# A change to a kernel

A Trainium2 kernel in raw Bass. Each change is traced through the code before it is run; then its result is given, and at the end why.

## The inputs

The reference program's inputs, by name, type and shape:

~~~text
L0_attn_x: float32 [16, 256, 128]
L0_attn_Wq: float32 [128, 128]
L0_attn_bq: float32 [128]
L0_attn_Wk: float32 [128, 128]
L0_attn_bk: float32 [128]
L0_attn_Wv: float32 [128, 128]
L0_attn_bv: float32 [128]
L0_attn_Wo: float32 [128, 128]
L0_attn_bo: float32 [128]
L0_ffn_gate_w: float32 [32, 128]
L0_ffn_gate_bias: float32 [32]
L0_ffn_expert_gate: float32 [32, 64, 128]
L0_ffn_expert_up: float32 [32, 64, 128]
L0_ffn_expert_down: float32 [32, 128, 64]
L0_ffn_shared_gate: float32 [128, 128]
L0_ffn_shared_up: float32 [128, 128]
L0_ffn_shared_down: float32 [128, 128]
~~~

## The kernel

This version passes the check below. Parts that the changes do not touch are left out, as marked.

~~~python
import concourse.bass as bass
from concourse import mybir
from contextlib import ExitStack
TOKENS, DIM = 4096, 128
SEQ, HEADS, HEAD_DIM = 256, 16, 8
EXPERTS, INTER = 32, 64
EXPERT_GROUPS, TOP_K, TOP_GROUPS = 4, 8, 2
ROUTED_SCALING = 2.5
LN_EPS = 1e-5
GROUP = 512
GROUPS = TOKENS // GROUP
TILES = GROUP // 128
SEQS = GROUP // SEQ
CHUNK = 64
CHUNKS = SEQ // CHUNK
QUADS = HEADS // 4
BLOCKS = EXPERTS * INTER // 128 + 1
ROUTED = BLOCKS - 1
PIECES = 4
PIECE = ROUTED // PIECES
SLOTS = BLOCKS
LAG = 4
RING = 4
EARLY_BLOCKS = 9
EARLY_COLS, LATE_COLS = slice(0, 128 * EARLY_BLOCKS), slice(128 * EARLY_BLOCKS, 128 * BLOCKS)
WARM = {"x1": 6, "x1T": 2, "up": 1, "weight": 4, "den": 3, "between": 2}
HALVES = (slice(0, GROUP // 2), slice(GROUP // 2, GROUP))
OUT_SLOTS = (7, 8)
FIRST_BLOCKS = (slice(0, 1), slice(1, 2), slice(2, 4))
POOL_LOWS = (9, 10, 11)
VECTOR_LOWS = BLOCKS - len(POOL_LOWS)
CONST_COLS = {"ident": 128, "block": 128, "tri": 64, "ones": 32, "lower": 16, "head": 4, "spread": 256}
def attention_moe_kernel(nc, xT_d, x_d, attn_w_d, attn_cols_d, bo_d, gate_bias_d,
                         up_d, down_d, const_d, out_d):
    F32, F32R = mybir.dt.float32, mybir.dt.float32r
    ALU = mybir.AluOpType
    ACT = mybir.ActivationFunctionType
    AX = mybir.AxisListType
    ctx = ExitStack()
    with ctx:
        def sb(name, shape, dt=F32):
            return ctx.enter_context(nc.sbuf_tensor(name, shape, dt))
        def sem(name):
            return ctx.enter_context(nc.semaphore(name))
# ... lines 45 to 90 left out
        NE = TILES * EXPERTS
        NG = TILES * EXPERT_GROUPS
# ... lines 93 to 101 left out
        weight_wide = sb("weight_wide", [128, 2 * PIECE, GROUP])
        units = [sb(f"units{i}", [128, GROUP]) for i in range(RING)]
# ... lines 104 to 114 left out
        weight_d = nc.dram_tensor("weight_d", (2, EXPERTS, GROUP), F32).ap()
        banks = [ctx.enter_context(nc.psum_tensor(f"bank{i}", [128, 512], F32)) for i in range(8)]
# ... lines 117 to 122 left out
        def score_bank(m, i):
            return (mid_banks + up_banks + [y_bank] + mid_banks)[i] if m == 0 else ([o_bank, work_bank] + mid_banks)[i % QUADS]
        def spread_banks(m):
            return (work_bank, y_bank) if m == 0 else mid_banks
# ... lines 127 to 134 left out
        gate_loaded, up_loaded, down_loaded, gate_split, up_split, down_split, setup_chain = (
            sem(n) for n in ("gate_loaded", "up_loaded", "down_loaded", "gate_split", "up_split", "down_split", "setup_chain"))
        bias_mm, bias_done, xT_loaded, q_proj = (sem(n) for n in ("bias_mm", "bias_done", "xT_loaded", "q_proj"))
        wqk_split, xT_hi_done, xT_lo_done = (sem(n) for n in ("wqk_split", "xT_hi_done", "xT_lo_done"))
        q_exp, k_proj, k_exp, q_masked, first_masked = (
            sem(n) for n in ("q_exp", "k_proj", "k_exp", "q_masked", "first_masked"))
        v_proj, v_copied, v_spread, kT_turned = (sem(n) for n in ("v_proj", "v_copied", "v_spread", "kT_turned"))
        kT_copied, kv_ready, kv_odd_ready, kv_copied, k_scanned = (
            sem(n) for n in ("kT_copied", "kv_ready", "kv_odd_ready", "kv_copied", "k_scanned"))
        qk_sum_done, scores_ready, probs_done, o_ready = (sem(n) for n in ("qk_sum_done", "scores_ready", "probs_done", "o_ready"))
        den_ready, den_copied, inv_done, inv_turned = (sem(n) for n in ("den_ready", "den_copied", "inv_done", "inv_turned"))
        inv_copied, attn_done, proj_ready, x_tok_loaded = (sem(n) for n in ("inv_copied", "attn_done", "proj_ready", "x_tok_loaded"))
        x_bias_done, resid_done, ln_chain, var1_done = (sem(n) for n in ("x_bias_done", "resid_done", "ln_chain", "var1_done"))
        rstd1_done, x1_done, x1_turned, x1T_copied = (sem(n) for n in ("rstd1_done", "x1_done", "x1_turned", "x1T_copied"))
        x1_hi_done, x1_lo_done, gate_ready, gate_exp, exp_turned = (
            sem(n) for n in ("x1_hi_done", "x1_lo_done", "gate_ready", "gate_exp", "exp_turned"))
        route_chain, weight_done, weight_turned, weightT_copied = (sem(n) for n in ("route_chain", "weight_done", "weight_turned", "weightT_copied"))
        weight_written, g_ready, u_ready, silu_done = (sem(n) for n in ("weight_written", "g_ready", "u_ready", "silu_done"))
        gated_done, hidden_done, down_done, y_copied = (sem(n) for n in ("gated_done", "hidden_done", "down_done", "y_copied"))
        hidden_hi_done, hidden_lo_done, pool_lo_done = (sem(n) for n in ("hidden_hi_done", "hidden_lo_done", "pool_lo_done"))
        y_turned, resid2_done, ln2_chain, var2_done = (sem(n) for n in ("y_turned", "resid2_done", "ln2_chain", "var2_done"))
        rstd2_done, neg_mean2_done, shift2_done = (sem(n) for n in ("rstd2_done", "neg_mean2_done", "shift2_done"))
        out_done, out_stored, last_done = (sem(n) for n in ("out_done", "out_stored", "last_done"))
        wide_loaded = [sem(f"wide_loaded{p}") for p in range(PIECES)]
        first_loaded = [sem(f"first_loaded{i}") for i in range(len(FIRST_BLOCKS))]
        def loads_of(p, groups):
            return 32 * (groups - 1 if p == 0 and groups > 0 else groups)
        def reached(count):
            return max(count, 0)
        def vector_lows(n):
            return n + 1 - sum(i <= n for i in POOL_LOWS)
        def ready_blocks(n, g):
            if g == 0 and n in (1, 2, 3):
                return ((), (0,), (1, 2))[n - 1]
            return (n - 1,) if n >= 1 else ()
        def block_at(n, g):
            return n if g < GROUPS - 1 else (n + 1) % BLOCKS
        def place(n, g):
            return (BLOCKS * g + n) % RING
        def schedule(slot):
            def steps(g, *slots, ffn=False, mid=False, front=False, tail=False):
                for n in slots:
                    slot(n, g, g % 2, ffn=ffn, mid=mid, front=front, tail=tail)
            steps(-2, *range(5, SLOTS), front=True)
            steps(-1, *range(7), mid=True)
            steps(-1, 5, 10, front=True)
            steps(-1, *range(7, 14), mid=True)
            steps(-1, 11, 12, 13, front=True)
            steps(0, 0, ffn=True)
            steps(-1, 14, front=True)
            steps(0, 1, ffn=True)
            steps(-1, 14, 16, mid=True)
            steps(0, 2, ffn=True)
            steps(-1, 15, 16, front=True)
            steps(0, 0, 1, 2, mid=True)
            steps(0, *range(3, SLOTS), ffn=True, mid=True, front=True)
            for g in range(1, GROUPS + 1):
                steps(g, *range(SLOTS), ffn=g < GROUPS, mid=g < GROUPS - 1, front=g < GROUPS - 2, tail=True)
        block = ctx.enter_context(nc.Block())
        @block.sync
        def _(sp):
            sp.dma_start(attn_w[:, :], attn_w_d).then_inc(w_attn_loaded, 16)
            sp.dma_start(attn_cols[:, :], attn_cols_d).then_inc(w_attn_loaded, 16)
            def slot(n, g, u, ffn, mid, front, tail):
                m, f = g + 1, g + 2
                if front and f > 0 and n == 5:
                    at = f * GROUP
                    sp.wait_ge(v_proj, reached(SEQS * f))
                    sp.sem_inc(apart, 1)
                    sp.dma_start(xT[:, :], xT_d[:, at:at + GROUP]).then_inc(xT_loaded, 16)
                if front and f > 0 and n == 12:
                    load_rows(f)
                    if f == 1:
                        sp.wait_ge(up_loaded, 16)
                        sp.sem_inc(apart, 1)
                        sp.dma_start(down_raw, down_d).then_inc(down_loaded, 16)
                if g == -2 and n == 5:
                    sp.dma_start(const[:, :], const_d).then_inc(const_loaded, 16)
                    sp.dma_start(row_bias[:, :], bo_d.partition_broadcast(128)).then_inc(const_loaded, 16)
                    sp.dma_start(gate_bias[:, :], gate_bias_d.partition_broadcast(128)).then_inc(const_loaded, 16)
                    load_rows(0)
                    sp.dma_start(gate_raw, up_d[:, 0:BLOCKS * 128]).then_inc(gate_loaded, 16)
                    sp.dma_start(up_raw, up_d[:, BLOCKS * 128:2 * BLOCKS * 128]).then_inc(up_loaded, 16)
                if g == GROUPS and n == 8:
                    for h, (done, count) in enumerate(((last_done, 1), (out_done, 2 * GROUPS - 1))):
                        tiles, at = slice(2 - 2 * h, 4 - 2 * h), (GROUPS - 1) * GROUP + 256 * (1 - h)
                        sp.wait_ge(done, count)
                        sp.sem_inc(apart, 1)
                        sp.dma_start(out_d[at:at + 256, :].rearrange("(a p) c -> p a c", p=128),
                                     out_sb[:, tiles, :]).then_inc(out_stored, 16)
                if tail and n == 8 and g < GROUPS:
                    t = g - 1
                    at = t * GROUP
                    sp.wait_ge(out_done, reached(2 * (t + 1)))
                    sp.sem_inc(apart, 1)
                    sp.dma_start(out_d[at:at + GROUP, :].rearrange("(a p) c -> p a c", p=128),
                                 out_sb[:, :, :]).then_inc(out_stored, 16)
                late = (5, 9) if g < GROUPS - 1 else (4, 7)
                if ffn and n in late:
                    load_wide(2 + late.index(n), g, u)
                if mid and n == 14:
                    for p in range(PIECES):
                        sp.wait_ge(wide_loaded[p], loads_of(p, m))
                        sp.sem_inc(apart, 1)
                    sp.wait_ge(weightT_copied, reached(m + 1))
                    sp.sem_inc(apart, 1)
                    sp.dma_start(weight_d[1 - u], weightT[:, :]).then_inc(weight_written, 16)
                if mid and n == 16:
                    if m == 0:
                        load_first()
                    else:
                        load_wide(0, m, 1 - u)
                if ffn and n == 2:
                    load_wide(1, g, u)
            def load_rows(m):
                sp.wait_ge(x_bias_done, reached(m))
                sp.sem_inc(apart, 1)
                sp.dma_start(x_tok[:, :, :], x_d[m * GROUP:(m + 1) * GROUP, :].rearrange("(a p) c -> p a c", p=128)
                             ).then_inc(x_tok_loaded, 16)
            def load_first():
                sp.wait_ge(weight_written, 16)
                sp.sem_inc(apart, 1)
                sp.wait_ge(gate_split, 3)
                sp.sem_inc(apart, 1)
                src = weight_d[0].rearrange("(b e) t -> e b t", e=2)
                for i, blocks in enumerate(FIRST_BLOCKS):
                    for e in range(2):
                        sp.dma_start(weight_wide[64 * e:64 * e + 64, blocks, :],
                                     src[e, blocks, :].partition_broadcast(64)).then_inc(first_loaded[i], 16)
            def load_wide(p, g, u):
                sp.wait_ge(weight_written, reached(16 * (g + 1)))
                sp.sem_inc(apart, 1)
                if g == 0:
                    sp.wait_ge(gate_split, 3)
                    sp.sem_inc(apart, 1)
                sp.wait_ge(hidden_done, reached(ROUTED * g + (1 if p == 1 else PIECE * (p - 1))))
                sp.sem_inc(apart, 1)
                src = weight_d[u].rearrange("(b e) t -> e b t", e=2)
                for e in range(2):
                    sp.dma_start(weight_wide[64 * e:64 * e + 64, PIECE * (p % 2):PIECE * (p % 2 + 1), :],
                                 src[e, PIECE * p:PIECE * (p + 1), :].partition_broadcast(64)
                                 ).then_inc(wide_loaded[p], 16)
            schedule(slot)
            sp.wait_ge(out_stored, 16 * (GROUPS + 1))
        @block.tensor
        def _(pe):
            def mm(out, lhsT, rhs, start=True, stop=True, **k):
                return nc.tensor.matmul(out, lhsT, rhs, start=start, stop=stop, **k)
            pe.wait_ge(setup_chain, 2)
            for _ in range(4):
                mm(y_bank[:, 0:256], unread[:, 0:128], unread[:, 128:384])
            pe.wait_ge(w_attn_loaded, 32)
            def up(n, g, u):
                if n == 0:
                    pe.wait_ge(x1_hi_done, reached(g + 1))
                    pe.wait_ge(x1_lo_done, reached(g + 1))
                if g == 0 and n in (0, EARLY_BLOCKS):
                    pe.wait_ge(gate_split, 2 if n == 0 else 3)
                    pe.wait_ge(up_split, 2 if n == 0 else 3)
                cols = slice(128 * block_at(n, g), 128 * block_at(n, g) + 128)
                for k, hi, lo, ready in ((2 * n, gate_hi, gate_lo, g_ready), (2 * n + 1, up_hi, up_lo, u_ready)):
                    before = k - 3
                    if before < 0:
                        before = {0: 2 * BLOCKS - 1, 1: 2 * BLOCKS - 3, 2: 2 * BLOCKS - 2}[k]
                        base = BLOCKS * (g - 1)
                    else:
                        base = BLOCKS * g
                    if before % 2:
                        pe.wait_ge(gated_done, reached(base + before // 2 + 1))
                    else:
                        pe.wait_ge(silu_done, reached(base + before // 2 + 1))
                    out = up_banks[k % 3][:, :]
                    mm(out, hi[:, cols], x1_hi[u][:, :], stop=False)
                    mm(out, hi[:, cols], x1_lo[u][:, :], start=False, stop=False)
                    mm(out, lo[:, cols], x1_hi[u][:, :], start=False).then_inc(ready, 1)
            def down(n, g):
                if n in POOL_LOWS:
                    pe.wait_ge(pool_lo_done, reached(len(POOL_LOWS) * g + POOL_LOWS.index(n) + 1))
                else:
                    pe.wait_ge(hidden_lo_done, reached(VECTOR_LOWS * g + vector_lows(n)))
                if g == 0 and n == 0:
                    pe.wait_ge(down_split, 2)
                if n == 0:
                    pe.wait_ge(y_copied, reached(g))
                cols, h = slice(128 * block_at(n, g), 128 * block_at(n, g) + 128), place(n, g)
                mm(y_bank[:, :], down_hi[:, cols], hidden_hi[h][:, :], start=n == 0, stop=False)
                mm(y_bank[:, :], down_hi[:, cols], hidden_lo[h][:, :], start=False, stop=False)
                mm(y_bank[:, :], down_lo[:, cols], hidden_hi[h][:, :], start=False, stop=n == BLOCKS - 1
                   ).then_inc(down_done, 1)
            def keep_warm(count):
                for _ in range(count):
                    mm(y_bank[:, 0:256], wqT, attn_w[:, 0:256])
            def scores(m, b, quads):
                for c in range(CHUNKS):
                    t = slice(b * SEQ + c * CHUNK, b * SEQ + (c + 1) * CHUNK)
                    for half in range(2):
                        for q in quads:
                            rows = slice(32 * q, 32 * q + 32)
                            last = mm(score_bank(m, QUADS * b + q)[64 * half:64 * half + 64, 128 * c:128 * c + 128],
                                      kT[rows, t], q_heads[rows, half:4:2, t])
                            if c == CHUNKS - 1 and half == 1:
                                last.then_inc(scores_ready, 1)
            def between_chunks(m, b):
                if b == 0:
                    pe.wait_ge(k_exp, reached(m + 1))
                    pe.wait_ge(q_exp, reached(m + 1))
                    pe.wait_ge(kv_copied, reached(SEQS * (m + 1)))
                    if m > 0:
                        pe.wait_ge(probs_done, SEQS * QUADS * m + QUADS + 1)
                for c in range(CHUNKS - 1):
                    t = slice(b * SEQ + (c + 1) * CHUNK, (b + 1) * SEQ)
                    mm(o_bank[:, t], kv_blocks[:, b, c, :], qT[:, t], start=c == 0, stop=False,
                       skip_group_check=True)
# ... lines 348 to 359 left out
            def projection(f, bank, w, cols):
                if f < 2:
                    return mm(bank[:, :], w, xT[:, :])
                mm(bank[:, :], wqk_hi[:, cols], xT_hi[:, :], stop=False)
                mm(bank[:, :], wqk_hi[:, cols], xT_lo[:, :], start=False, stop=False)
                return mm(bank[:, :], wqk_lo[:, cols], xT_hi[:, :], start=False)
            def turn_exponentials(m):
                pe.wait_ge(gate_exp, reached(m + 1))
                nc.tensor.transpose(exp_neg, exp_negT[:, :], ident).then_inc(exp_turned, 1)
            def slot(n, g, u, ffn, mid, front, tail):
                m, f = g + 1, g + 2
                if tail and n == 0:
                    down(BLOCKS - LAG, g - 1)
                if ffn and g == 0 and n in (1, 2):
                    keep_warm(WARM["up"])
                if ffn:
                    up(n, g, u)
                if tail and 0 < n < LAG:
                    down(BLOCKS - LAG + n, g - 1)
                if mid and n == 10:
                    if m == 0:
                        keep_warm(WARM["x1T"])
                    pe.wait_ge(x1T_copied, reached(m + 1))
                    pe.wait_ge(x1_done, reached(m + 1))
                    for i in range(TILES):
                        last = mm(mid_banks[0][EXPERTS * i:EXPERTS * (i + 1), 0:128],
                                  gate_wT, x1T[:, 128 * i:128 * i + 128])
                    last.then_inc(gate_ready, 1)
                if ffn and n >= LAG:
                    down(n - LAG, g)
                if mid and not front and n == (10 if m == 0 else 11):
                    turn_exponentials(m)
                if tail and n == 4:
                    t = g - 1
                    pe.wait_ge(kv_copied, reached(SEQS * min(t + 3, GROUPS)))
                    pe.wait_ge(y_copied, reached(t + 1))
                    if mid:
                        pe.wait_ge(probs_done, SEQS * QUADS * m + QUADS + 2)
                    for i in range(TILES):
                        if t == GROUPS - 1 and i == TILES // 2:
                            pe.wait_ge(y_copied, GROUPS + 1)
                        bank = o_bank if t == GROUPS - 1 and i >= TILES // 2 else work_bank
                        last = nc.tensor.transpose(bank[:, 128 * i:128 * i + 128],
                                                   yT[:, 128 * i:128 * i + 128], ident)
                        if i == TILES - 1 or t == GROUPS - 1 and i == TILES // 2 - 1:
                            last.then_inc(y_turned, 1)
                if mid and n == 0:
# ... lines 407 to 430 left out
                if mid and n == 3:
                    between_chunks(m, 1)
                if mid and n == (3 if m == 0 else 4):
                    pe.wait_ge(inv_done, reached(m + 1))
                    pe.wait_ge(probs_done, reached(SEQS * QUADS * m + (6 if m == 0 else SEQS * QUADS)))
                    for i in range(2):
                        for half in range(2):
# ... lines 438 to 440 left out
                            if i == 1:
                                last.then_inc(inv_turned, 1)
                if mid and n == 3:
                    within_chunks(m, 1)
                if mid and n == 6:
                    pe.wait_ge(attn_done, reached(m + 1))
                    for i in range(TILES):
                        last = mm(mid_banks[0][:, 128 * i:128 * i + 128], attnT[:, 128 * i:128 * i + 128], woT)
                    last.then_inc(proj_ready, 1)
                if mid and n == 9:
                    if m == 0:
                        keep_warm(WARM["x1"])
                    pe.wait_ge(x1_done, reached(m + 1))
                    pe.wait_ge(inv_copied, reached(m + 1))
                    for i in range(TILES):
                        last = nc.tensor.transpose(mid_banks[1][:, 128 * i:128 * i + 128],
                                                   x1[1 - u][:, i, :], ident)
                    last.then_inc(x1_turned, 1)
                if front and n == 10:
# ... lines 460 to 497 left out
                if front and n == 14:
                    pe.wait_ge(v_copied, reached(SEQS * (f + 1)))
                    pe.wait_ge(kT_copied, reached(SEQS * (f + 1)))
                    for b, c in ((0, 0), (0, 1), (0, 2), (1, 1), (1, 0), (1, 2)):
                        rows, i = slice(64 * (c % 2), 64 * (c % 2) + 64), 2 * b + c // 2
                        at = 128 * b if c % 2 else SEQ * b + 64 * c
                        last = mm(seq_banks[c % 2][:, at:at + 128], k_tok[rows, i, :], v_tok[rows, i, :])
                        if (b, c) in ((1, 1), (1, 2)):
                            last.then_inc(kv_ready if c == 2 else kv_odd_ready, 1)
                if mid and n == 14:
                    if m == 0:
                        keep_warm(WARM["weight"])
                    pe.wait_ge(weight_done, reached(m + 1))
                    pe.wait_ge(x1_hi_done, reached(m + 1))
                    for i in range(TILES):
                        last = nc.tensor.transpose(mid_banks[1][0:EXPERTS, 128 * i:128 * i + 128],
                                                   weight[:, EXPERTS * i:EXPERTS * (i + 1)], ident)
                    last.then_inc(weight_turned, 1)
                if front and n == 16:
                    if f == 0:
                        pe.wait_ge(bias_done, 1)
                        pe.wait_ge(first_masked, 1)
                    else:
                        pe.wait_ge(kv_copied, SEQS * (f + 1))
                        pe.wait_ge(weightT_copied, f)
# ... lines 523 to 530 left out
        def _(act):
# ... lines 532 to 535 left out
            def masked_queries(f, *heads):
                act.wait_ge(q_exp, reached(f + 1))
                act.wait_ge(const_loaded, 48)
                for j in heads:
                    last = nc.scalar.activation(q_heads[:, j, :], qT[:, :], ACT.Copy, scale=in_quad[:, j:j + 1])
                if 3 in heads:
                    last.then_inc(q_masked, 1)
            def high_part(n, g):
                if block_at(n, g) == 0:
                    act.wait_ge(gated_done, reached(BLOCKS * g + n + 1))
                else:
                    act.wait_ge(hidden_done, reached(ROUTED * g + block_at(n, g)))
                act.wait_ge(down_done, reached(BLOCKS * g + n - RING + 1))
                nc.scalar.activation(hidden_hi[place(n, g)][:, :], units[place(n, g)][:, :], ACT.Copy
                                     ).then_inc(hidden_hi_done, 1)
            def slot(n, g, u, ffn, mid, front, tail):
                m, f = g + 1, g + 2
                if tail and n == 4:
                    t = g - 1
                    act.wait_ge(down_done, reached(BLOCKS * (t + 1)))
                    act.wait_ge(y_turned, reached(t))
                    for c in (HALVES if t == GROUPS - 1 else (slice(0, GROUP),)):
                        nc.scalar.activation(yT[:, c], y_bank[:, c], ACT.Copy).then_inc(y_copied, 1)
                if ffn:
                    act.wait_ge(g_ready, reached(BLOCKS * g + n + 1))
                    in_group, before = divmod(BLOCKS * g + n - RING, BLOCKS)
                    if before in POOL_LOWS:
                        act.wait_ge(pool_lo_done, reached(len(POOL_LOWS) * in_group + POOL_LOWS.index(before) + 1))
                    else:
                        act.wait_ge(hidden_lo_done, reached(VECTOR_LOWS * in_group + vector_lows(before)))
                    nc.scalar.activation(units[place(n, g)][:, :], up_banks[2 * n % 3][:, :], ACT.Silu
                                         ).then_inc(silu_done, 1)
                if mid and n == 4:
                    act.wait_ge(inv_turned, reached(2 * (m + 1)))
                    act.wait_ge(attn_done, reached(m))
                    for half in range(2):
                        last = nc.scalar.activation(inv_denT[:, 256 * half:256 * half + 256],
                                                    spread_banks(m)[half][:, 0:256], ACT.Copy)
                    last.then_inc(inv_copied, 1)
                if mid and n == 9:
                    act.wait_ge(x1_turned, reached(m + 1))
                    act.wait_ge(gate_ready, reached(m))
                    act.wait_ge(x1_lo_done, reached(m))
                    nc.scalar.activation(x1T[:, :], mid_banks[1][:, :], ACT.Copy).then_inc(x1T_copied, 1)
                    act.wait_ge(u_ready, reached(BLOCKS * (m - 1) + 1))
                    nc.scalar.activation(x1_hi[1 - u][:, :], mid_banks[1][:, :], ACT.Copy
                                         ).then_inc(x1_hi_done, 1)
                if mid and n == 10:
                    act.wait_ge(gate_ready, reached(m + 1))
                    act.wait_ge(exp_turned, reached(m))
                    nc.scalar.activation(exp_negT[:, :], mid_banks[0][:, 0:NE], ACT.Exp, scale=-1.0
                                         ).then_inc(gate_exp, 1)
                if front and n == 10:
                    act.wait_ge(k_proj, reached(f + 1))
                    act.wait_ge(o_ready, reached(f))
                    act.wait_ge(kT_turned, reached(SEQS * f))
                    act.wait_ge(k_scanned, reached(SEQS * f))
# ... lines 593 to 622 left out
                    for half in range(2):
                        for odd in range(2):
                            rows, dims = slice(64 * half, 64 * half + 64), slice(HEAD_DIM * half, HEAD_DIM * (half + 1))
                            first = (b * CHUNKS + 2 * odd) * QUADS
                            last = nc.scalar.activation(
                                v_pair[rows, first:first + 2 * QUADS, 0:4:3, dims],
                                v_tok[64 * odd:64 * odd + 64, 2 * b:2 * b + 2, :].rearrange(
                                    "p i (q j d) -> p (i q) j d", j=2, d=16)[:, :, :, dims], ACT.Copy)
                    last.then_inc(v_spread, 1)
                if mid and n == 14:
                    act.wait_ge(weight_turned, reached(m + 1))
                    act.wait_ge(weight_written, reached(16 * m))
                    nc.scalar.activation(weightT[:, :], mid_banks[1][0:EXPERTS, :], ACT.Copy
                                         ).then_inc(weightT_copied, 1)
                if tail and n == 0:
                    high_part(BLOCKS - 1, g - 1)
                if mid and n == 0:
                    act.wait_ge(den_ready, reached(m + 1))
                    act.wait_ge(inv_done, reached(m))
                    nc.scalar.activation(den_cols[:, :], work_bank[:, 0:128], ACT.Copy).then_inc(den_copied, 1)
                if ffn:
                    for b in ready_blocks(n, g):
                        high_part(b, g)
                if tail and n in OUT_SLOTS and (g < GROUPS or n == OUT_SLOTS[0]):
                    t = g - 1
                    act.wait_ge(shift2_done, reached(t + 1))
# ... lines 649 to 670 left out
        def _(dve):
            V = nc.vector
# ... lines 673 to 677 left out
            def rows_bias():
                dve.wait_ge(const_loaded, 48)
                dve.wait_ge(bias_mm, 1)
                V.tensor_tensor(row_bias[:, :], mid_banks[0][:, 0:DIM], row_bias[:, :], ALU.add
                                ).then_inc(bias_done, 1)
            def low_part(n, g):
                dve.wait_ge(hidden_hi_done, reached(BLOCKS * g + n + 1))
                V.tensor_tensor(hidden_lo[place(n, g)][:, :], units[place(n, g)][:, :],
                                hidden_hi[place(n, g)][:, :].bitcast(F32), ALU.subtract).then_inc(hidden_lo_done, 1)
            def masked_probs(m, pair):
                for i in (2 * pair, 2 * pair + 1):
                    b, q = divmod(i, QUADS)
                    dve.wait_ge(scores_ready, reached(SEQS * QUADS * m + i + 1))
                    if i == 0:
                        dve.wait_ge(o_ready, reached(m))
                    V.tensor_tensor(probs[:, b, q, :, :, :].rearrange("p c j s -> p (c j) s"),
                                    score_bank(m, i)[:, :].rearrange("p (c s) -> p c s", s=CHUNK),
                                    tri.unsqueeze(1).to_broadcast([128, 2 * CHUNKS, CHUNK]), ALU.mult
                                    ).then_inc(probs_done, 1)
            NORM_LINKS = 2
            def norm_stats(rows, st, mv, var, chain, base, done):
                for i in range(TILES):
                    last = V.bn_stats(st[:, i, :], rows[:, i, :])
                last.then_inc(chain, 1)
                dve.wait_ge(chain, reached(base + 1))
                dve.sem_inc(apart, 1)
                for i in range(TILES):
                    last = V.bn_aggr(mv[:, i, :], st[:, i, :])
                last.then_inc(chain, 1)
                dve.wait_ge(chain, reached(base + NORM_LINKS))
                V.tensor_scalar(var[:, :], mv[:, :, 1], LN_EPS, None, ALU.add).then_inc(done, 1)
            def normalise(dst, rows, mv, rstd, done):
                for i in range(TILES):
                    last = V.tensor_scalar(dst[:, i, :], rows[:, i, :], mv[:, i, 0:1], rstd[:, i:i + 1],
                                           ALU.subtract, ALU.mult)
                last.then_inc(done, 1)
            ROUTE_LINKS = 15
            def by_tile(a):
                return a.rearrange("p (a e) -> p a e", a=TILES)
            def by_group(a):
                return a.rearrange("p (k e) -> p k e", k=NG)
            def linked(ins, m, number):
                ins.then_inc(route_chain, 1)
                dve.wait_ge(route_chain, reached(ROUTE_LINKS * m + number))
                dve.sem_inc(apart, 1)
            def expert_scores(m):
                dve.wait_ge(exp_turned, reached(m + 1))
                linked(V.tensor_scalar(exp_neg, exp_neg, 1.0, None, ALU.add), m, 1)
                linked(V.reciprocal(score, exp_neg), m, 2)
                linked(V.tensor_tensor(by_tile(choice[:, :]), by_tile(score),
                                       gate_bias[:, :].unsqueeze(1).to_broadcast([128, TILES, EXPERTS]), ALU.add), m, 3)
            def group_tops(m):
                for k in range(NG):
                    last = V.max(top_of_group[:, k, :], by_group(choice[:, :])[:, k, :])
                linked(last, m, 4)
            def masked_experts(m):
                V.tensor_reduce(group_score, top_of_group[:, :, 0:2], AX.X, ALU.add)
                linked(V.tensor_reduce(own_score[:, :], top_of_group[:, :, 0:2], AX.X, ALU.add), m, 5)
                own = own_score[:, :].unsqueeze(2).to_broadcast([128, NG, EXPERT_GROUPS])
                other = group_score.rearrange("p (a h) -> p a h", a=TILES).unsqueeze(2).to_broadcast(
                    [128, TILES, EXPERT_GROUPS, EXPERT_GROUPS])
                own4 = own.rearrange("p (a h) k -> p a h k", a=TILES)
                four = lambda a: a.rearrange("p (a h) k -> p a h k", a=TILES)
                greater, equal = ahead[:, :, 0, :], ahead[:, :, 1, :]
                V.tensor_tensor(four(greater), other, own4, ALU.is_gt)
                linked(V.tensor_tensor(four(equal), other, own4, ALU.is_equal), m, 6)
                linked(V.tensor_tensor(four(equal), four(equal),
                                       lower.rearrange("p (h k) -> p h k", k=EXPERT_GROUPS).unsqueeze(1).to_broadcast(
                                           [128, TILES, EXPERT_GROUPS, EXPERT_GROUPS]), ALU.mult), m, 7)
                linked(V.tensor_reduce(group_rank, ahead[:, :, :, :].rearrange("p k t h -> p k (t h)"),
                                       AX.X, ALU.add), m, 8)
                linked(V.scalar_tensor_tensor(
                    by_group(masked[:, :]), group_rank.unsqueeze(2).to_broadcast([128, NG, EXPERTS // EXPERT_GROUPS]),
                    float(TOP_GROUPS), by_group(choice[:, :]), ALU.is_lt, ALU.mult), m, 9)
            def expert_weights(m):
                for i in range(TILES):
                    last = V.max(top_vals[:, i, :], by_tile(masked[:, :])[:, i, :])
                linked(last, m, 10)
                for i in range(TILES):
                    last = V.match_replace(out=by_tile(replaced[:, :])[:, i, :], in_to_replace=top_vals[:, i, :],
                                           in_values=by_tile(masked[:, :])[:, i, :], imm_value=-3.0e38)
                linked(last, m, 11)
                dve.wait_ge(weight_turned, reached(m))
                linked(V.scalar_tensor_tensor(weight[:, :], replaced[:, :], -2.0e38, score, ALU.is_lt, ALU.mult), m, 12)
                linked(V.tensor_reduce(weight_sum, by_tile(weight[:, :]), AX.X, ALU.add), m, 13)
                linked(V.tensor_scalar(weight_sum, weight_sum, 1e-20, 1.0 / ROUTED_SCALING,
                                       ALU.add, ALU.mult), m, 14)
                linked(V.reciprocal(weight_sum, weight_sum), m, 15)
                V.tensor_tensor(by_tile(weight[:, :]), by_tile(weight[:, :]),
                                weight_sum.unsqueeze(2).to_broadcast([128, TILES, EXPERTS]), ALU.mult
                                ).then_inc(weight_done, 1)
            def masked_states(f):
                dve.wait_ge(o_ready, reached(f))
                dve.wait_ge(kv_odd_ready, reached(f + 1))
                V.tensor_tensor(kv_blocks[:, :, 1, :],
                                seq_banks[1][:, 0:SEQS * 128].rearrange("p (b d) -> p b d", d=128),
                                block_mask.unsqueeze(1).to_broadcast([128, SEQS, 128]), ALU.mult
                                ).then_inc(kv_copied, 1)
                dve.wait_ge(kv_ready, reached(f + 1))
                V.tensor_tensor(kv_blocks[:, :, 0:3:2, :],
                                seq_banks[0][:, :].rearrange("p (b c d) -> p b c d", b=SEQS, d=128),
                                block_mask.unsqueeze(1).unsqueeze(1).to_broadcast([128, SEQS, 2, 128]), ALU.mult
                                ).then_inc(kv_copied, 1)
            def k_totals(f):
                dve.wait_ge(k_exp, reached(f + 1))
                dve.wait_ge(den_ready, reached(f))
                for b in range(SEQS):
                    k = kT[:, b * SEQ:(b + 1) * SEQ]
                    V.tensor_tensor_scan(k_sum[:, b * SEQ:(b + 1) * SEQ], k, k if f < 2 else route[:, 0:SEQ], 0.0, ALU.add, ALU.bypass
                                         ).then_inc(k_scanned, 1)
            def low_parts(n, g, ffn, tail):
                if tail and n == 0:
                    low_part(BLOCKS - 1, g - 1)
                if ffn:
                    for b in ready_blocks(n, g):
                        if b not in POOL_LOWS:
                            low_part(b, g)
            def last_rows(t, u):
# ... lines 796 to 814 left out
                V.tensor_scalar(var2[:, :], mean_var2[:, :, 1], LN_EPS, None, ALU.add).then_inc(var2_done, 1)
                V.tensor_scalar(neg_mean2[:, :], mean_var2[:, :, 0], -1.0, None, ALU.mult).then_inc(neg_mean2_done, 1)
                dve.wait_ge(rstd2_done, t + 1)
                for i in (2, 3):
                    last = V.tensor_scalar(out_sb[:, i, :], out_sb[:, i, :], mean_var2[:, i, 0:1], rstd2[:, i:i + 1],
                                           ALU.subtract, ALU.mult)
                last.then_inc(last_done, 1)
            def slot(n, g, u, ffn, mid, front, tail):
                m, f = g + 1, g + 2
                if ffn and g == 0 and n == 0:
                    masked_states(1)
                if ffn:
                    dve.wait_ge(u_ready, reached(BLOCKS * g + n + 1))
                    dve.wait_ge(silu_done, reached(BLOCKS * g + n + 1))
                    V.tensor_tensor(units[place(n, g)][:, :], up_banks[(2 * n + 1) % 3][:, :], units[place(n, g)][:, :], ALU.mult
                                    ).then_inc(gated_done, 1)
                if mid and n < 3:
                    masked_probs(m, 1 + n)
                if mid and n == (0 if m == 0 else 2):
                    dve.wait_ge(den_copied, reached(m + 1))
                    dve.wait_ge(inv_turned, reached(2 * m))
                    V.reciprocal(inv_den[:, :], den_cols[:, :]).then_inc(inv_done, 1)
                if tail and n == 4 and g < GROUPS:
                    t = g - 1
                    dve.wait_ge(y_turned, reached(t + 1))
                    dve.wait_ge(out_stored, reached(16 * t))
# ... lines 841 to 846 left out
                    norm_stats(out_sb, stats2, mean_var2, var2, ln2_chain, NORM_LINKS * t, var2_done)
                    V.tensor_scalar(neg_mean2[:, :], mean_var2[:, :, 0], -1.0, None, ALU.mult).then_inc(neg_mean2_done, 1)
                if g == GROUPS and n == 4:
                    last_rows(g - 1, 1 - u)
                if mid and n == 5:
                    dve.wait_ge(o_ready, reached(m + 1))
                    dve.wait_ge(inv_copied, reached(m + 1))
                    dve.wait_ge(proj_ready, reached(m))
                    V.tensor_tensor(attnT[:, :], o_bank[:, :], inv_denT[:, :], ALU.mult).then_inc(attn_done, 1)
                if mid and n == 6:
                    dve.wait_ge(proj_ready, reached(m + 1))
# ... lines 858 to 874 left out
                if front and f == 0 and n == 14:
                    rows_bias()
                    dve.wait_ge(q_exp, 1)
                    for j in range(2):
                        last = V.tensor_scalar(q_heads[:, j, :], qT[:, :], in_quad[:, j:j + 1], None, ALU.mult)
                    last.then_inc(first_masked, 1)
                if front and f == 0 and n == 15:
                    masked_states(f)
                if front and n == 16:
                    masked_probs(f, 0)
                if mid and n == 10:
                    expert_scores(m)
                    group_tops(m)
                if mid and n == 11:
                    masked_experts(m)
                if mid and n == 12:
                    expert_weights(m)
                low_parts(n, g, ffn, tail)
            schedule(slot)
        @block.gpsimd
        def _(pool):
            G = nc.gpsimd
            G.memset(v_pair[:, :, :, :], 0.0).then_inc(zeroed, 1)
            def rows_and_bias(m):
                pool.wait_ge(x_tok_loaded, reached(16 * (m + 1)))
                pool.wait_ge(resid_done, reached(m))
                pool.wait_ge(bias_done, 1)
                G.tensor_tensor(x_bias[:, :, :], x_tok[:, :, :],
                                row_bias[:, :].unsqueeze(1).to_broadcast([128, TILES, DIM]), ALU.add
                                ).then_inc(x_bias_done, 1)
            def weight_lows(low, raw, high, split, cols):
                pool.wait_ge(split, 1)
                G.tensor_tensor(low[:, cols], raw[:, cols], high[:, cols].bitcast(F32), ALU.subtract
                                ).then_inc(split, 1)
            def q_times_totals(f):
                pool.wait_ge(k_scanned, reached(SEQS * (f + 1)))
                pool.wait_ge(q_exp, reached(f + 1))
                G.tensor_tensor(k_sum[:, :], k_sum[:, :], qT[:, :], ALU.mult).then_inc(qk_sum_done, 1)
            def slot(n, g, u, ffn, mid, front, tail):
                m, f = g + 1, g + 2
                if ffn and block_at(n, g) > 0:
                    w = block_at(n, g) - 1
                    if g == 0 and w in (0, 1, 2):
                        pool.wait_ge(first_loaded[w], 32)
                    elif w % PIECE == 0:
                        pool.wait_ge(wide_loaded[w // PIECE], loads_of(w // PIECE, g + 1))
                    pool.wait_ge(gated_done, reached(BLOCKS * g + n + 1))
                    G.tensor_tensor(units[place(n, g)][:, :], units[place(n, g)][:, :],
                                    weight_wide[:, w % (2 * PIECE), :], ALU.mult
                                    ).then_inc(hidden_done, 1)
                if mid and m > 0 and n == 3:
                    rows_and_bias(m)
# ... lines 927 to 931 left out
                if tail and n == 5:
                    t = g - 1
                    pool.wait_ge(rstd2_done, reached(t + 1))
                    pool.wait_ge(neg_mean2_done, reached(t + 1))
                    G.tensor_tensor(shift2[:, :], neg_mean2[:, :], rstd2[:, :], ALU.mult).then_inc(shift2_done, 1)
                if mid and n == 6:
                    pool.wait_ge(setup_chain, 2)
                    pool.wait_ge(var1_done, reached(m + 1))
                    pool.wait_ge(x1_done, reached(m))
                    G.tensor_tensor(rstd1[:, :], var1[:, :], neg_half[:, :], ALU.pow).then_inc(rstd1_done, 1)
                if g == 0 and n == 7:
                    pool.wait_ge(wqk_split, 1)
                    G.tensor_tensor(wqk_lo[:, :], attn_w[:, 0:2 * DIM], wqk_hi[:, :].bitcast(F32), ALU.subtract
                                    ).then_inc(wqk_split, 1)
                if front and f > 1 and n == 8:
                    pool.wait_ge(xT_hi_done, f - 1)
                    G.tensor_tensor(xT_lo[:, :], xT[:, :], xT_hi[:, :].bitcast(F32), ALU.subtract).then_inc(xT_lo_done, 1)
                if mid and n == 9:
                    pool.wait_ge(x1T_copied, reached(m + 1))
                    pool.wait_ge(x1_hi_done, reached(m + 1))
                    pool.wait_ge(u_ready, reached(BLOCKS * (m - 1) + 1))
                    G.tensor_tensor(x1_lo[1 - u][:, :], x1T[:, :], x1_hi[1 - u][:, :].bitcast(F32), ALU.subtract
                                    ).then_inc(x1_lo_done, 1)
                if front and f != 1 and n == 15:
                    q_times_totals(f)
                if mid and m == 0 and n == 13:
                    q_times_totals(1)
                if ffn and n - 1 in POOL_LOWS:
                    pool.wait_ge(hidden_hi_done, reached(BLOCKS * g + n))
                    b = place(n - 1, g)
                    G.tensor_tensor(hidden_lo[b][:, :], units[b][:, :], hidden_hi[b][:, :].bitcast(F32), ALU.subtract
                                    ).then_inc(pool_lo_done, 1)
                if g == -2 and n == 16:
# ... lines 965 to 989 left out
def kernel(**inputs):
# ... lines 991 to 995 left out
    def up_layout(routed, shared):
        return np.concatenate([shared, routed.reshape(EXPERTS * INTER, DIM)], axis=0).T
    def down_layout(routed, shared):
        rows = np.concatenate([shared.T, routed.transpose(0, 2, 1).reshape(EXPERTS * INTER, DIM)], axis=0)
        return rows.reshape(BLOCKS, 128, DIM).transpose(1, 0, 2).reshape(128, BLOCKS * DIM)
# ... lines 1001 to 1016 left out
    args = [nc.dram_tensor(k, v.shape, F32, kind="ExternalInput").ap() for k, v in arrays.items()]
    out = nc.dram_tensor("out_dram", (TOKENS, DIM), F32, kind="ExternalOutput").ap()
# ... lines 1019 to 1022 left out
~~~

## The check

Each version is built for the chip and then run in the instruction-level simulator with its race detector on. The run must end, and the outputs must be finite and agree with the reference within bounds. A version can fail by a data race, a semaphore race, a deadlock, NaN or inf, wrong values, a read of memory that it has not written, or a refusal by the build. The simulator fills memory that was never written with NaN and refuses most reads of bytes that still belong to an earlier tile. The race detector takes semaphore waits and drains, with what follows from them, as order. Queue order serves between TensorE's matmuls and transposes, except in the row-tile case below; on another engine it does not order a compute instruction's write after an earlier compute instruction's read, whatever the distance. It also counts as data races, when nothing orders them, two engines on one PSUM bank and 32-partition quadrant, reads included; two matmuls from different row tiles of one tiling mode into one bank and quadrant; and two Pool instructions in which different Q7 cores both read or both write the same 16 partitions, the cores being counted from each operand's start partition. A wait on an engine's compute instruction covers its earlier compute instructions. Most reads of SBUF or PSUM bytes last written under another tensor's name are refused, padding included.

## Change 1, to the kernel above

~~~diff
--- before.py
+++ after.py
@@ -155,6 +155,7 @@
         y_turned, resid2_done, ln2_chain, var2_done = (sem(n) for n in ("y_turned", "resid2_done", "ln2_chain", "var2_done"))
         rstd2_done, neg_mean2_done, shift2_done = (sem(n) for n in ("rstd2_done", "neg_mean2_done", "shift2_done"))
         out_done, out_stored, last_done = (sem(n) for n in ("out_done", "out_stored", "last_done"))
+        last_hidden_done = sem("last_hidden_done")
         wide_loaded = [sem(f"wide_loaded{p}") for p in range(PIECES)]
         first_loaded = [sem(f"first_loaded{i}") for i in range(len(FIRST_BLOCKS))]
         def loads_of(p, groups):
@@ -169,6 +170,10 @@
             return (n - 1,) if n >= 1 else ()
         def block_at(n, g):
             return n if g < GROUPS - 1 else (n + 1) % BLOCKS
+        def turned_at(m):
+            return 9 if m < GROUPS - 1 else 8
+        def weights_at(m):
+            return 14 if m < GROUPS - 1 else 15
         def place(n, g):
             return (BLOCKS * g + n) % RING
         def schedule(slot):
@@ -244,7 +249,9 @@
                         load_first()
                     else:
                         load_wide(0, m, 1 - u)
-                if ffn and n == 2:
+                    if m == GROUPS - 1:
+                        load_wide(1, m, 1 - u)
+                if ffn and n == 2 and g < GROUPS - 1:
                     load_wide(1, g, u)
             def load_rows(m):
                 sp.wait_ge(x_bias_done, reached(m))
@@ -267,7 +274,7 @@
                 if g == 0:
                     sp.wait_ge(gate_split, 3)
                     sp.sem_inc(apart, 1)
-                sp.wait_ge(hidden_done, reached(ROUTED * g + (1 if p == 1 else PIECE * (p - 1))))
+                sp.wait_ge(hidden_done, reached(ROUTED * g + (1 if p == 1 and g < GROUPS - 1 else PIECE * (p - 1))))
                 sp.sem_inc(apart, 1)
                 src = weight_d[u].rearrange("(b e) t -> e b t", e=2)
                 for e in range(2):
@@ -376,7 +383,7 @@
                     up(n, g, u)
                 if tail and 0 < n < LAG:
                     down(BLOCKS - LAG + n, g - 1)
-                if mid and n == 10:
+                if mid and n == turned_at(m) + 1:
                     if m == 0:
                         keep_warm(WARM["x1T"])
                     pe.wait_ge(x1T_copied, reached(m + 1))
@@ -387,7 +394,7 @@
                     last.then_inc(gate_ready, 1)
                 if ffn and n >= LAG:
                     down(n - LAG, g)
-                if mid and not front and n == (10 if m == 0 else 11):
+                if mid and not front and n == 10:
                     turn_exponentials(m)
                 if tail and n == 4:
                     t = g - 1
@@ -447,7 +454,7 @@
                     for i in range(TILES):
                         last = mm(mid_banks[0][:, 128 * i:128 * i + 128], attnT[:, 128 * i:128 * i + 128], woT)
                     last.then_inc(proj_ready, 1)
-                if mid and n == 9:
+                if mid and n == turned_at(m):
                     if m == 0:
                         keep_warm(WARM["x1"])
                     pe.wait_ge(x1_done, reached(m + 1))
@@ -504,7 +511,7 @@
                         last = mm(seq_banks[c % 2][:, at:at + 128], k_tok[rows, i, :], v_tok[rows, i, :])
                         if (b, c) in ((1, 1), (1, 2)):
                             last.then_inc(kv_ready if c == 2 else kv_odd_ready, 1)
-                if mid and n == 14:
+                if mid and n == weights_at(m):
                     if m == 0:
                         keep_warm(WARM["weight"])
                     pe.wait_ge(weight_done, reached(m + 1))
@@ -543,6 +550,8 @@
             def high_part(n, g):
                 if block_at(n, g) == 0:
                     act.wait_ge(gated_done, reached(BLOCKS * g + n + 1))
+                elif g == GROUPS - 1 and block_at(n, g) == ROUTED:
+                    act.wait_ge(last_hidden_done, 1)
                 else:
                     act.wait_ge(hidden_done, reached(ROUTED * g + block_at(n, g)))
                 act.wait_ge(down_done, reached(BLOCKS * g + n - RING + 1))
@@ -572,7 +581,7 @@
                         last = nc.scalar.activation(inv_denT[:, 256 * half:256 * half + 256],
                                                     spread_banks(m)[half][:, 0:256], ACT.Copy)
                     last.then_inc(inv_copied, 1)
-                if mid and n == 9:
+                if mid and n == turned_at(m):
                     act.wait_ge(x1_turned, reached(m + 1))
                     act.wait_ge(gate_ready, reached(m))
                     act.wait_ge(x1_lo_done, reached(m))
@@ -580,7 +589,7 @@
                     act.wait_ge(u_ready, reached(BLOCKS * (m - 1) + 1))
                     nc.scalar.activation(x1_hi[1 - u][:, :], mid_banks[1][:, :], ACT.Copy
                                          ).then_inc(x1_hi_done, 1)
-                if mid and n == 10:
+                if mid and n == turned_at(m) + 1:
                     act.wait_ge(gate_ready, reached(m + 1))
                     act.wait_ge(exp_turned, reached(m))
                     nc.scalar.activation(exp_negT[:, :], mid_banks[0][:, 0:NE], ACT.Exp, scale=-1.0
@@ -629,7 +638,7 @@
                                 v_tok[64 * odd:64 * odd + 64, 2 * b:2 * b + 2, :].rearrange(
                                     "p i (q j d) -> p (i q) j d", j=2, d=16)[:, :, :, dims], ACT.Copy)
                     last.then_inc(v_spread, 1)
-                if mid and n == 14:
+                if mid and n == weights_at(m):
                     act.wait_ge(weight_turned, reached(m + 1))
                     act.wait_ge(weight_written, reached(16 * m))
                     nc.scalar.activation(weightT[:, :], mid_banks[1][0:EXPERTS, :], ACT.Copy
@@ -749,7 +758,7 @@
                 linked(V.scalar_tensor_tensor(
                     by_group(masked[:, :]), group_rank.unsqueeze(2).to_broadcast([128, NG, EXPERTS // EXPERT_GROUPS]),
                     float(TOP_GROUPS), by_group(choice[:, :]), ALU.is_lt, ALU.mult), m, 9)
-            def expert_weights(m):
+            def chosen_experts(m):
                 for i in range(TILES):
                     last = V.max(top_vals[:, i, :], by_tile(masked[:, :])[:, i, :])
                 linked(last, m, 10)
@@ -757,6 +766,7 @@
                     last = V.match_replace(out=by_tile(replaced[:, :])[:, i, :], in_to_replace=top_vals[:, i, :],
                                            in_values=by_tile(masked[:, :])[:, i, :], imm_value=-3.0e38)
                 linked(last, m, 11)
+            def expert_weights(m):
                 dve.wait_ge(weight_turned, reached(m))
                 linked(V.scalar_tensor_tensor(weight[:, :], replaced[:, :], -2.0e38, score, ALU.is_lt, ALU.mult), m, 12)
                 linked(V.tensor_reduce(weight_sum, by_tile(weight[:, :]), AX.X, ALU.add), m, 13)
@@ -828,6 +838,11 @@
                     dve.wait_ge(silu_done, reached(BLOCKS * g + n + 1))
                     V.tensor_tensor(units[place(n, g)][:, :], up_banks[(2 * n + 1) % 3][:, :], units[place(n, g)][:, :], ALU.mult
                                     ).then_inc(gated_done, 1)
+                if g == GROUPS - 1 and block_at(n, g) == ROUTED:
+                    dve.wait_ge(wide_loaded[PIECES - 1], loads_of(PIECES - 1, GROUPS))
+                    dve.wait_ge(gated_done, BLOCKS * g + n + 1)
+                    V.tensor_tensor(units[place(n, g)][:, :], units[place(n, g)][:, :],
+                                    weight_wide[:, 2 * PIECE - 1, :], ALU.mult).then_inc(last_hidden_done, 1)
                 if mid and n < 3:
                     masked_probs(m, 1 + n)
                 if mid and n == (0 if m == 0 else 2):
@@ -884,10 +899,13 @@
                     masked_probs(f, 0)
                 if mid and n == 10:
                     expert_scores(m)
+                if mid and n == (10 if m < GROUPS - 1 else 11):
                     group_tops(m)
-                if mid and n == 11:
+                if mid and n == (11 if m < GROUPS - 1 else 12):
                     masked_experts(m)
-                if mid and n == 12:
+                if mid and n == (12 if m < GROUPS - 1 else 13):
+                    chosen_experts(m)
+                if mid and n == (12 if m < GROUPS - 1 else 14):
                     expert_weights(m)
                 low_parts(n, g, ffn, tail)
             schedule(slot)
@@ -912,7 +930,7 @@
                 G.tensor_tensor(k_sum[:, :], k_sum[:, :], qT[:, :], ALU.mult).then_inc(qk_sum_done, 1)
             def slot(n, g, u, ffn, mid, front, tail):
                 m, f = g + 1, g + 2
-                if ffn and block_at(n, g) > 0:
+                if ffn and block_at(n, g) > 0 and (g < GROUPS - 1 or block_at(n, g) < ROUTED):
                     w = block_at(n, g) - 1
                     if g == 0 and w in (0, 1, 2):
                         pool.wait_ge(first_loaded[w], 32)
@@ -946,7 +964,7 @@
                 if front and f > 1 and n == 8:
                     pool.wait_ge(xT_hi_done, f - 1)
                     G.tensor_tensor(xT_lo[:, :], xT[:, :], xT_hi[:, :].bitcast(F32), ALU.subtract).then_inc(xT_lo_done, 1)
-                if mid and n == 9:
+                if mid and n == turned_at(m):
                     pool.wait_ge(x1T_copied, reached(m + 1))
                     pool.wait_ge(x1_hi_done, reached(m + 1))
                     pool.wait_ge(u_ready, reached(BLOCKS * (m - 1) + 1))
~~~

### Trace

1. Hunks in order.
- New semaphore `last_hidden_done`.
- Helpers `turned_at(m)` (8 for m = 7, else 9) and `weights_at(m)` (15 for m = 7, else 14).
- SP: piece 1 of group 7 is loaded in slot (16, g=6) instead of (2, g=7). Its wait on `hidden_done` changes.
- PE: gate matmul at `turned_at(m) + 1`, `turn_exponentials` at slot 10, x1 transpose at `turned_at(m)`, weight transpose at `weights_at(m)`. Banks `mid_banks[0]`, `mid_banks[1]`, `exp_neg`.
- ACT: `high_part` waits `last_hidden_done` for block 16 of group 7; x1T/x1_hi, exp and weightT copies move.
- DVE: `expert_weights` is split, routing is spread over slots 10 to 14 for m = 7, and block 16 of group 7 is multiplied here.
- Pool: skips that block; x1_lo moves to `turned_at(m)`.

2. Constants: BLOCKS = 17, ROUTED = 16, PIECE = 4, GROUPS = 8. Group m = 7 is handled in `mid` at g = 6, u = 0. There `front` is `g < 6`, false. `block_at(n, 7)` is (n + 1) % 17: n = 15 gives 16, n = 16 gives 0.

3. Does the new load of piece 1 overwrite live weights? `load_wide(1, 7, 1)` waits `weight_written` >= 128, then `hidden_done` >= 16*7 + 4*0 = 112. Groups 0 to 6 give exactly 7*16 = 112 increments, so Pool has read piece 3 of group 6 from slots 4:8 of `weight_wide`. The source is `weight_d[1 - u]` = `weight_d[1]`, just stored in slot 14. Piece 0 waits 108, so piece 2 has been read from slots 0:4. Both are closed by those waits.

4. Can the counts of `wide_loaded[1]` mix? SP in slot 14 of g = 6 waits `loads_of(1, 7)` = 224, before the two new DMAs bring it to 256. Pool waits 224 for group 6 and 256 for group 7 at w = 4. Pool's 224 wait lies before `hidden_done` 112. One load per group remains: m = 1 to 6 and group 0 still load at n == 2, and group 7 is excluded by `g < GROUPS - 1`. Pieces 2 and 3 of group 7 wait 116 and 120, after w = 3 and w = 7. Counts agree.

5. Could SP block the rest? At (14, g=6) it waits `weightT_copied` >= 8, now made by ACT in slot 15. DVE weights finish in slot 14, PE transposes in 15, ACT copies in 15. Group 6's pieces 2 and 3 were issued at slots 5 and 9, and SP's output store at 8, so nothing those engines need is behind the wait. PE before its transpose in slot 15 needs `down(11, 6)`: `pool_lo_done` >= 3*6 + 3 = 21, which Pool makes in slot 12. Pool in slot 16 needs only `gated_done`. No cycle.

6. The DVE multiply at (15, g=7). `place(15, 7)` = 134 % 4 = 2. DVE waits `wide_loaded[3]` >= 256 and `gated_done` >= 119 + 16 = 135, exactly its own preceding increment, which orders the read-modify-write after the gating. The Trainium skill's Vector engine page says same-engine order alone does not make such a read safe, so this wait matters. Pool would use w = 15, column 15 % 8 = 7; the new line reads `2 * PIECE - 1` = 7. Piece 3 writes 4:8 in both 64-partition halves, so the column is written. All operands are fp32 SBUF tensors on 128 partitions, legal for DVE.

7. Is piece 3 reachable without that instruction? It needs `hidden_done` >= 120, from Pool blocks 1 to 8 of group 7 (slots 0 to 7). DVE is in slot 15; no loop arises.

8. Readers of the result: ACT runs `high_part(15, 7)` in slot 16 and waits `last_hidden_done` >= 1, from the multiply. `low_part(15, 7)` waits `hidden_hi_done` >= 135, after ACT's read and so after the multiply. PE's `down(15, 7)` waits `hidden_lo_done`. Block 0 at n = 16 still waits `gated_done` 136. Pool makes 15 increments in group 7, total 127; block 15 waits 112 + 15 = 127. The printed waits never ask for 128. The multiply occurs once, since `steps(7, ...)` visits 15 once and `steps(8, ...)` gives block 16 only for g == 8, excluded by `g == GROUPS - 1`. Whether left-out `last_rows` waits `hidden_done` is not shown.

9. Earlier x1 transpose at (8, g=6). PE waits `x1_done` >= 8 and `inv_copied` >= 8 after `up(8)` and `down(4)`. `mid_banks[1]` last held a spread half in slot 4, read by ACT, closed by `inv_copied`. `mid_banks[0]` (projection) was read by DVE before x1; `x1_done` is awaited again at the gate matmul in slot 9. Deadlock question: if DVE normalised in slot 9, its `u_ready` wait for slot 9 would need `up(9)`, behind PE's wait. The DVE slot of `normalise` is left out; Pool computes `rstd1` in slot 6, so slot 7 or 8 is possible and either is free of a cycle: ahead of `low_parts`, DVE slot 8 needs only `up(8)` and `silu(8)`.

10. ACT in slot 8: silu(8), then x1T after `x1_turned` 8, `gate_ready` 7, `x1_lo_done` 7. Then `u_ready` >= 17*6 + 1 = 103 covers group 5's reads of `x1_hi[1]`. Afterwards come `high_part(7, 6)` and the output rows; no earlier PE, DVE or Pool wait needs them. Pool slot 8 waits `x1T_copied`, `x1_hi_done`, both 8. No cycle.

11. Slot 9: PE gate needs `x1T_copied` 8; ACT exp needs `gate_ready` 8 and `exp_turned` 7. Slot 10: PE turns after `gate_exp` 8; DVE `expert_scores` waits `exp_turned` 8. For m = 0 all slots are as before: 9, 10, 10, 14, and gate stands ahead of the turn in slot 10.

12. Routing links: 1 to 3 in slot 10, 4 in 11, 5 to 9 in 12, 10 and 11 in 13, 12 to 15 in 14. With base 105 they stay consecutive. For m < 7, `chosen_experts` and `expert_weights` both run in slot 12 in the old order. Can `exp_neg`, `score` or the scratch be overwritten over the longer span? At g = 6 there is no front work, and the printed tail work ends by slot 8. The weight transpose waits `weight_done` 8, after the last DVE use, and `x1_hi_done` 8, after ACT's read of `mid_banks[1]`. ACT's copy waits `weight_written` 112, so `weightT` is free.

13. The extra semaphore is one more in the list. No SBUF or PSUM grows.

14. Weighing: the riskiest new access is the DVE multiply of `units[2]` with `weight_wide` column 7, closed by the waits on 256 and 135 and by `last_hidden_done`. The remaining doubt is the left-out DVE slot that makes `x1_done`, and the left-out tail. The printed lines show no fault, so the forecast is a pass.

Verdict before the run: it passes the check (chance of passing: 84 in 100).

### Result

The version passed the check. It also gave the right result on a Trainium2 chip.

## Why change 1 passed

A near version failed with a semaphore race:

~~~text
SemaphoreRace: DVE (I-7072) increments semaphore 166:hidden_done from 127 to 128 and is not ordered after Activation (I-5267)'s wait for it >= 127, which can be met by Pool (I-7631) (incremented it to 127) and also by this update: on hardware the wait may pass after either.
~~~

From that version to this one:

~~~diff
--- before.py
+++ after.py
@@ -156,4 +156,5 @@
         rstd2_done, neg_mean2_done, shift2_done = (sem(n) for n in ("rstd2_done", "neg_mean2_done", "shift2_done"))
         out_done, out_stored, last_done = (sem(n) for n in ("out_done", "out_stored", "last_done"))
+        last_hidden_done = sem("last_hidden_done")
         wide_loaded = [sem(f"wide_loaded{p}") for p in range(PIECES)]
         first_loaded = [sem(f"first_loaded{i}") for i in range(len(FIRST_BLOCKS))]
@@ -550,4 +551,6 @@
                 if block_at(n, g) == 0:
                     act.wait_ge(gated_done, reached(BLOCKS * g + n + 1))
+                elif g == GROUPS - 1 and block_at(n, g) == ROUTED:
+                    act.wait_ge(last_hidden_done, 1)
                 else:
                     act.wait_ge(hidden_done, reached(ROUTED * g + block_at(n, g)))
@@ -840,5 +843,5 @@
                     dve.wait_ge(gated_done, BLOCKS * g + n + 1)
                     V.tensor_tensor(units[place(n, g)][:, :], units[place(n, g)][:, :],
-                                    weight_wide[:, 2 * PIECE - 1, :], ALU.mult).then_inc(hidden_done, 1)
+                                    weight_wide[:, 2 * PIECE - 1, :], ALU.mult).then_inc(last_hidden_done, 1)
                 if mid and n < 3:
                     masked_probs(m, 1 + n)
~~~

The easiest place to break was moving the last routed product of group 7 from Pool to DVE while ACT still counts products. Pool now makes 16*7 + 15 = 127 increments of `hidden_done`, and `high_part(14, 7)` waits for 127 because `block_at(14, 7)` is 15.

In the near version the DVE product also ended in `.then_inc(hidden_done, 1)`. Nothing orders that increment after Pool's 127th: DVE waits only for `wide_loaded[PIECES - 1]` and its own `gated_done`. ACT issues `silu` of slot 15 before `high_part(14, 7)`, so DVE can get there first. ACT's wait could then pass on 126 Pool increments plus the DVE one, and copy `units[place(14, 7)]` before Pool's product has landed. The message names this: DVE takes `hidden_done` from 127 to 128, unordered after ACT's wait for 127. The rule, that a wait must not be met by different unordered increments, comes from the check and the message.

Here the product increments `last_hidden_done`, and the `elif` in `high_part` waits for 1 on it. Each semaphore has one incrementing engine, so 127 means that all of Pool's products are done, and 1 means that DVE's is.

The trace in hindsight. The forecast was right. Step 8 decided it: Pool's total of 127, the wait for 127 on block 15, and the separate `last_hidden_done` for block 16. It did not ask what sharing `hidden_done` would do, which is the near version's race.

Step 9 rested on the left-out DVE slot that makes `x1_done`, and step 8 left `last_rows` open. The pass settles both as far as the checker goes: no deadlock and no wait that cannot be met. The chip run gave the right result.

To carry over. When one item of a counted series moves to another engine, check whether its increment could stand in for an increment that an existing wait means. If nothing orders it after that wait or after the increments that the wait counts, give it its own semaphore and move its reader's wait there.
